# Language-conditioned adapter with layer norm, then expert MLP, both residual

A Trainium2 kernel in raw Bass, and a series of changes to it. Each change is traced through the code, then its result is given.

The kernel keeps the shared MLP weights in SBUF and loops over 16 batches, running the MLP of one batch beside the adapter and layer norm of the next. Each float32 matmul operand is split into float32r `hi` and `lo` tiles, and the tensor engine sums `hi*hi`, `hi*lo` and `lo*hi` in PSUM. GpSimd prepares the weight splits, the reciprocal square root and the residual sums; ScalarE applies Gelu and Relu and writes the `hi` halves of activations; VectorE writes their `lo` halves, the moments and the outputs. The sync engine issues all DMAs. Ordering between engines, and between most dependent instructions of one engine, is by explicit semaphores, most of whose targets grow linearly with the batch number.

## The reference

~~~python
import numpy as np
import jax
import jax.numpy as jnp
def _softmax(x, axis=-1):
    return jax.nn.softmax(x, axis=axis)
def _gelu(x):
    return jax.nn.gelu(x, approximate=True)
def _silu(x):
    return jax.nn.silu(x)
def _sigmoid(x):
    return jax.nn.sigmoid(x)
def _layernorm(x, axis=-1, eps=1e-05):
    m = jnp.mean(x, axis=axis, keepdims=True)
    v = jnp.var(x, axis=axis, keepdims=True)
    return (x - m) / jnp.sqrt(v + eps)
def _scatter_add(tgt, idx, src, axis=0):
    return tgt.at[idx].add(src)
def _segment_sum(src, seg, n):
    return jax.ops.segment_sum(src, seg, n)
kernel_name = 'mk_cond_resid_d2_seqx_r2_c74ad0'
def setup_inputs(seed: int=0):
    np.random.seed(seed)
    _w = jnp.asarray
    def _rec_inputs():
        import jax
        import jax.numpy as jnp
        _rk = jax.random.key(seed)
        x = -7.109e-05 + 0.9999 * jax.random.normal(jax.random.fold_in(_rk, 1), (16, 512, 512), jnp.float32)
        _lenS = 512 - jax.random.randint(jax.random.fold_in(_rk, 7), (16,), 0, max(1, 512 // 4) + 1, jnp.int32)
        _lenS2 = 512 - jax.random.randint(jax.random.fold_in(_rk, 8), (16,), 0, max(1, 512 // 4) + 1, jnp.int32)
        itok_B_0_8 = jax.random.randint(jax.random.fold_in(_rk, 11), (16,), 0, 9, jnp.int32)
        itok_B_0_7 = jax.random.randint(jax.random.fold_in(_rk, 12), (16,), 0, 8, jnp.int32)
        return (x, itok_B_0_8, itok_B_0_7)
    x, itok_B_0_8, itok_B_0_7 = _rec_inputs()
    def _L0_cond_setup():
        import jax, jax.numpy as jnp
        import numpy as np
        LN_EPS = 1e-05
        key = jax.random.key(seed)
        ks = jax.random.split(key, 8)
        B, S, H, A, L = (32, 1024, 512, 128, 10)
        return {'hidden_states': jax.random.normal(ks[0], (B, S, H), dtype=jnp.float32), 'language_ids': jax.random.randint(ks[1], (B,), 0, L, dtype=jnp.int64), 'W1': jax.random.normal(ks[2], (L, H, A), dtype=jnp.float32) * (1.0 / np.sqrt(H)), 'b1': jnp.zeros((L, A), dtype=jnp.float32), 'W2': jax.random.normal(ks[3], (L, A, H), dtype=jnp.float32) * (1.0 / np.sqrt(A)), 'b2': jnp.zeros((L, H), dtype=jnp.float32), 'gamma': jnp.ones((L, H), dtype=jnp.float32), 'beta': jnp.zeros((L, H), dtype=jnp.float32)}
    _L0_cond_all = _L0_cond_setup()
    _L0_cond_in = {k: v for k, v in _L0_cond_all.items() if k in ('W1', 'b1', 'W2', 'b2', 'gamma', 'beta')}
    del _L0_cond_all
    def _L1_cond_setup():
        import jax, jax.numpy as jnp
        import numpy as np
        IN, HID, OUT, PART, E = (512, 2048, 512, 128, 8)
        B, N = (16, 1024)
        key = jax.random.key(seed)
        ks = jax.random.split(key, 8)
        s1 = 1.0 / np.sqrt(IN)
        s2 = 1.0 / np.sqrt(HID)
        return {'x': jax.random.normal(ks[0], (B, N, IN), dtype=jnp.float32), 'indices': jax.random.randint(ks[1], (B,), 0, E, dtype=jnp.int64), 'W1': jax.random.uniform(ks[2], (IN, HID), jnp.float32, -s1, s1), 'b1': jax.random.uniform(ks[3], (HID,), jnp.float32, -s1, s1), 'W2': jax.random.uniform(ks[4], (HID, OUT - PART), jnp.float32, -s2, s2), 'b2': jax.random.uniform(ks[5], (OUT - PART,), jnp.float32, -s2, s2), 'We': jax.random.uniform(ks[6], (E, HID, PART), jnp.float32, -s2, s2), 'be': jax.random.uniform(ks[7], (E, PART), jnp.float32, -s2, s2)}
    _L1_cond_all = _L1_cond_setup()
    _L1_cond_in = {k: v for k, v in _L1_cond_all.items() if k in ('W1', 'b1', 'W2', 'b2', 'We', 'be')}
    del _L1_cond_all
    return {'x': x, 'itok_B_0_8': itok_B_0_8, 'itok_B_0_7': itok_B_0_7, 'L0_cond_W1': _L0_cond_in['W1'], 'L0_cond_b1': _L0_cond_in['b1'], 'L0_cond_W2': _L0_cond_in['W2'], 'L0_cond_b2': _L0_cond_in['b2'], 'L0_cond_gamma': _L0_cond_in['gamma'], 'L0_cond_beta': _L0_cond_in['beta'], 'L1_cond_W1': _L1_cond_in['W1'], 'L1_cond_b1': _L1_cond_in['b1'], 'L1_cond_W2': _L1_cond_in['W2'], 'L1_cond_b2': _L1_cond_in['b2'], 'L1_cond_We': _L1_cond_in['We'], 'L1_cond_be': _L1_cond_in['be']}
def reference(x, itok_B_0_8, itok_B_0_7, L0_cond_W1, L0_cond_b1, L0_cond_W2, L0_cond_b2, L0_cond_gamma, L0_cond_beta, L1_cond_W1, L1_cond_b1, L1_cond_W2, L1_cond_b2, L1_cond_We, L1_cond_be):
    import jax
    import jax.numpy as jnp
    def _L0_cond_ref(hidden_states, language_ids, W1, b1, W2, b2, gamma, beta):
        import jax, jax.numpy as jnp
        import numpy as np
        LN_EPS = 1e-05
        w1 = W1[language_ids]
        w2 = W2[language_ids]
        h = jnp.einsum('bsh,bha->bsa', hidden_states, w1) + b1[language_ids][:, None, :]
        h = jax.nn.relu(h)
        adapted = jnp.einsum('bsa,bah->bsh', h, w2) + b2[language_ids][:, None, :]
        x = hidden_states + adapted
        mean = jnp.mean(x, axis=-1, keepdims=True)
        var = jnp.mean(jnp.square(x - mean), axis=-1, keepdims=True)
        normed = (x - mean) * jax.lax.rsqrt(var + LN_EPS)
        return normed * gamma[language_ids][:, None, :] + beta[language_ids][:, None, :]
    def _L1_cond_ref(x, indices, W1, b1, W2, b2, We, be):
        import jax, jax.numpy as jnp
        import numpy as np
        IN, HID, OUT, PART, E = (512, 2048, 512, 128, 8)
        B, N = (16, 1024)
        h = jax.nn.gelu(jnp.einsum('bni,ih->bnh', x, W1) + b1, approximate=False)
        shared_x = jnp.einsum('bnh,ho->bno', h, W2) + b2
        We_sel = We[indices]
        be_sel = be[indices]
        expert_x = jnp.einsum('bnh,bhp->bnp', h, We_sel) + be_sel[:, None, :]
        return jnp.concatenate([shared_x, expert_x], axis=-1)
    x = x + _L0_cond_ref(x, itok_B_0_8, L0_cond_W1, L0_cond_b1, L0_cond_W2, L0_cond_b2, L0_cond_gamma, L0_cond_beta)
    x = x + _L1_cond_ref(x, itok_B_0_7, L1_cond_W1, L1_cond_b1, L1_cond_W2, L1_cond_b2, L1_cond_We, L1_cond_be)
    return x
_drawn_inputs = setup_inputs
def setup_inputs(seed=0):
    import zlib
    import numpy as np
    out = dict(_drawn_inputs(seed))
    spreads = {'L0_cond_b1': (0.0, 0.1),
     'L0_cond_b2': (0.0, 0.1),
     'L0_cond_gamma': (1.0, 0.2),
     'L0_cond_beta': (0.0, 0.1)}
    factors = {'L1_cond_b1': 8.0, 'L1_cond_b2': 8.0, 'L1_cond_be': 8.0}
    for name, (base, spread) in spreads.items():
        noise = np.random.default_rng([zlib.crc32(name.encode()), seed]).standard_normal(out[name].shape)
        drawn = base * np.exp(spread * noise) if base else spread * noise
        out[name] = jnp.asarray(drawn.astype(out[name].dtype))
    for name, factor in factors.items():
        out[name] = (out[name] * factor).astype(out[name].dtype)
    return out
~~~

## The kernel

This version passes the check below.

~~~python
import numpy as np
import concourse.bass as bass
from concourse import mybir
P = 128
class Batch:
    def __init__(self, reg, offset):
        self.reg, self.offset = reg, offset
    def index(self):
        return self.reg + self.offset
    def count(self, per_batch, extra):
        return self.reg * per_batch + (self.offset * per_batch + extra)
def build(nc, xT, x, lang, expert, a_w1, a_b1, a_w2, a_b2, a_gamma, a_beta,
          m_w1, m_b1, m_w2, m_b2, m_we, m_be, out):
    f32, f32r, i32 = mybir.dt.float32, mybir.dt.float32r, mybir.dt.int32
    ALU, ACT = mybir.AluOpType, mybir.ActivationFunctionType
    EPS = 1e-5
    BATCHES, TOK, D = x.shape
    HID = m_b1.shape[0] * m_b1.shape[1]
    SHARED, PART = m_w2.shape[1], m_we.shape[-1]
    LANGS, EXPERTS = a_w1.shape[0], m_we.shape[0]
    KC = D // P
    TT = TOK // P
    HC = HID // P
    LAG = 2
    PAIRS = HC // 2
    def sb(name, shape, dt=f32):
        return nc.alloc_sbuf_tensor(name, shape, dt)
    w1_hi, w1_lo = (sb(f"w1_{h}", [P, HC, KC, P], f32r) for h in ("hi", "lo"))
    w2_hi, w2_lo = (sb(f"w2_{h}", [P, HC, D], f32r) for h in ("hi", "lo"))
    x1T_hi, x1T_lo = (sb(f"x1T_{h}", [P, KC, TOK], f32r) for h in ("hi", "lo"))
    g_raw = sb("g_raw", [P, 2, TOK])
    g_hi, g_lo = (sb(f"g_{h}", [P, 2, TOK], f32r) for h in ("hi", "lo"))
    x1 = sb("x1", [P, TT, D])
    resid = sb("resid", [P, TT, D])
    expert_raw = sb("expert_raw", [P, 2, 2, PART])
    m_bias = sb("m_bias", [P, D])
    m_b1_sb = sb("m_b1_sb", [P, HC])
    xT_raw = sb("xT_raw", [P, 2, TOK])
    xT_hi, xT_lo = (sb(f"xT_{h}", [P, 2, TOK], f32r) for h in ("hi", "lo"))
    x_sb = sb("x_sb", [P, TT, D])
    u = sb("u", [P, 2, D])
    a_w_raw = sb("a_w_raw", [P, 2, D])
    aw1_hi, aw1_lo = (sb(f"aw1_{h}", [P, KC, P], f32r) for h in ("hi", "lo"))
    aw2_hi, aw2_lo = (sb(f"aw2_{h}", [P, D], f32r) for h in ("hi", "lo"))
    h0_raw = xT_raw[:, 0, :]
    h0_hi, h0_lo = (sb(f"h0_{h}", [P, TOK], f32r) for h in ("hi", "lo"))
    b2_bc, gamma_bc, beta_bc = (sb(n, [P, D]) for n in ("b2_bc", "gamma_bc", "beta_bc"))
    a_b1_sb = sb("a_b1_sb", [P, 1])
    stats = sb("stats", [P, 6])
    mean_var = sb("mean_var", [P, 2, 2])
    var_eps = sb("var_eps", [P, 2])
    rstd = sb("rstd", [P, 2])
    spare = sb("spare", [P, 1])
    ones = sb("ones", [P, 1, 1])
    minus_half = sb("minus_half", [P, 1])
    ident = sb("ident", [P, P])
    w_raw = resid
    up = [nc.alloc_psum_tensor(f"up{n}", [P, TOK], f32) for n in range(2)]
    down = [nc.alloc_psum_tensor(f"down{t}", [P, D], f32) for t in range(TT)]
    aux = [nc.alloc_psum_tensor(f"aux{n}", [P, TOK], f32) for n in range(2)]
    def sem(name):
        return nc.alloc_semaphore(name)
    in_xT = [sem(f"in_xT{n}") for n in range(2)]
    in_x = [sem(f"in_x{t}") for t in range(TT)]
    in_aw = [sem(f"in_aw{n}") for n in range(2)]
    in_vec, in_b1, in_mb, in_const = sem("in_vec"), sem("in_b1"), sem("in_mb"), sem("in_const")
    in_e = [sem(f"in_e{n}") for n in range(2)]
    in_w = [sem(f"in_w{n}") for n in range(4)]
    out_done = [sem(f"out_done{t}") for t in range(TT)]
    pe_up, pe_down, pe_y = sem("pe_up"), sem("pe_down"), sem("pe_y")
    pe_a1, pe_a2, pe_tr = sem("pe_a1"), sem("pe_a2"), sem("pe_tr")
    act_g, act_ghi, act_xhi = sem("act_g"), sem("act_ghi"), sem("act_xhi")
    act_h0, act_h0hi, act_x1hi = sem("act_h0"), sem("act_h0hi"), sem("act_x1hi")
    dve_glo, dve_xlo, dve_h0lo, dve_x1lo = sem("dve_glo"), sem("dve_xlo"), sem("dve_h0lo"), sem("dve_x1lo")
    dve_u, dve_st, dve_mv, dve_var, dve_nrm, dve_out = (
        sem(n) for n in ("dve_u", "dve_st", "dve_mv", "dve_var", "dve_nrm", "dve_out"))
    pool_c, pool_ident, pool_aw, pool_awh = sem("pool_c"), sem("pool_ident"), sem("pool_aw"), sem("pool_awh")
    pool_xb, pool_rstd, pool_gm, pool_x1, pool_res = (
        sem(n) for n in ("pool_xb", "pool_rstd", "pool_gm", "pool_x1", "pool_res"))
    pool_eh, pool_e, pool_wh, pool_w = sem("pool_eh"), sem("pool_e"), sem("pool_wh"), sem("pool_w")
    def raw(ap):
        return ap.bitcast(f32)
    def three_passes(eng, bank, a_hi, a_lo, b_hi, b_lo, first, last):
        eng.matmul(bank, a_hi, b_hi, start=first, stop=False)
        eng.matmul(bank, a_hi, b_lo, start=False, stop=False)
        return eng.matmul(bank, a_lo, b_hi, start=False, stop=last)
    def pe_up_step(eng, i, j):
        if j >= 2:
            eng.wait_ge(act_g, i.count(HC, j - 1))
        eng.wait_ge(pool_w, 2 * j + 1)
        for k in range(KC):
            if j == 0:
                eng.wait_ge(dve_x1lo, i.count(KC, k + 1))
            last = three_passes(eng, up[j % 2][:, :], w1_hi[:, j, k, :], w1_lo[:, j, k, :],
                                x1T_hi[:, k, :], x1T_lo[:, k, :], k == 0, k == KC - 1)
        last.then_inc(pe_up, 1)
    def pe_down_step(eng, i, j):
        if j == 0:
            eng.wait_ge(dve_out, i.count(TT, 0))
        eng.wait_ge(pool_w, 2 * j + 2)
        if j % 2 == 0:
            eng.wait_ge(pool_e, i.count(PAIRS, j // 2 + 1))
        eng.wait_ge(dve_glo, i.count(HC, j + 1))
        for t in range(TT):
            s = slice(t * P, (t + 1) * P)
            last = three_passes(eng, down[t][:, :], g_hi[:, j % 2, s], g_lo[:, j % 2, s],
                                w2_hi[:, j, :], w2_lo[:, j, :], j == 0, j == HC - 1)
            if j == HC - 1:
                last.then_inc(pe_y, 1)
            elif t == TT - 1:
                last.then_inc(pe_down, 1)
    def pe_adapter_up(eng, m, k):
        if k == 0:
            eng.wait_ge(pool_aw, m.count(2, 1))
        eng.wait_ge(dve_xlo, m.count(KC, k + 1))
        three_passes(eng, aux[0][:, :], aw1_hi[:, k, :], aw1_lo[:, k, :], xT_hi[:, k % 2, :],
                     xT_lo[:, k % 2, :], k == 0, k == KC - 1).then_inc(pe_a1, 1)
    def pe_adapter_down(eng, m, t):
        if t == 0:
            eng.wait_ge(pool_aw, m.count(2, 2))
            eng.wait_ge(dve_h0lo, m.count(1, 1))
        if t >= 2:
            eng.wait_ge(dve_u, m.count(TT, t - 1))
        s = slice(t * P, (t + 1) * P)
        three_passes(eng, aux[(t + 1) % 2][:, :], h0_hi[:, s], h0_lo[:, s],
                     aw2_hi[:, :], aw2_lo[:, :], True, True).then_inc(pe_a2, 1)
    def pe_transpose(eng, m, c):
        if c == 0:
            eng.wait_ge(pool_x1, m.count(TT, TT))
        if c >= 2:
            eng.wait_ge(dve_x1lo, m.count(KC, c - 1))
        for t in range(TT):
            last = eng.transpose(aux[(c + 1) % 2][:, t * P:(t + 1) * P],
                                 x1[:, t, c * P:(c + 1) * P], ident[:, :])
        last.then_inc(pe_tr, 1)
    def act_gelu(eng, i, j):
        eng.wait_ge(pe_up, i.count(HC, j + 1))
        eng.wait_ge(dve_glo, i.count(HC, max(j - 1, 0)))
        eng.activation(g_raw[:, j % 2, :], up[j % 2][:, :], ACT.Gelu,
                       bias=m_b1_sb[:, j:j + 1]).then_inc(act_g, 1)
    def act_gelu_hi(eng, i, j):
        eng.wait_ge(act_g, i.count(HC, j + 1))
        if j >= 2:
            eng.wait_ge(pe_down, i.count(HC - 1, j - 1))
        else:
            eng.wait_ge(pe_y, i.count(TT, 0))
        eng.copy(g_hi[:, j % 2, :], g_raw[:, j % 2, :]).then_inc(act_ghi, 1)
    def act_xT_hi(eng, m, k):
        eng.wait_ge(in_xT[k % 2], m.count(16 * KC // 2, 16 * (k // 2 + 1)))
        eng.wait_ge(pe_a1, m.count(KC, max(k - 1, 0)))
        eng.copy(xT_hi[:, k % 2, :], xT_raw[:, k % 2, :]).then_inc(act_xhi, 1)
    def act_relu(eng, m):
        eng.wait_ge(pe_a1, m.count(KC, KC))
        eng.wait_ge(dve_xlo, m.count(KC, KC))
        eng.wait_ge(in_b1, m.count(16, 16))
        eng.activation(h0_raw, aux[0][:, :], ACT.Relu, bias=a_b1_sb[:, 0:1]).then_inc(act_h0, 1)
        eng.wait_ge(act_h0, m.count(1, 1))
        eng.wait_ge(pe_a2, m.count(TT, 0))
        eng.copy(h0_hi[:, :], h0_raw).then_inc(act_h0hi, 1)
    def act_x1T_hi(eng, m, c):
        eng.wait_ge(pe_tr, m.count(KC, c + 1))
        eng.wait_ge(pe_up, m.count(HC, 0))
        eng.copy(x1T_hi[:, c, :], aux[(c + 1) % 2][:, :]).then_inc(act_x1hi, 1)
    def dve_gelu_lo(eng, i, j):
        eng.wait_ge(act_ghi, i.count(HC, j + 1))
        eng.tensor_tensor(g_lo[:, j % 2, :], g_raw[:, j % 2, :], raw(g_hi[:, j % 2, :]),
                          ALU.subtract).then_inc(dve_glo, 1)
    def dve_xT_lo(eng, m, k):
        eng.wait_ge(act_xhi, m.count(KC, k + 1))
        eng.tensor_tensor(xT_lo[:, k % 2, :], xT_raw[:, k % 2, :], raw(xT_hi[:, k % 2, :]),
                          ALU.subtract).then_inc(dve_xlo, 1)
    def dve_relu_lo(eng, m):
        eng.wait_ge(act_h0hi, m.count(1, 1))
        eng.tensor_tensor(h0_lo[:, :], h0_raw, raw(h0_hi[:, :]), ALU.subtract).then_inc(dve_h0lo, 1)
    def dve_x1T_lo(eng, m, c):
        eng.wait_ge(act_x1hi, m.count(KC, c + 1))
        eng.tensor_tensor(x1T_lo[:, c, :], aux[(c + 1) % 2][:, :], raw(x1T_hi[:, c, :]),
                          ALU.subtract).then_inc(dve_x1lo, 1)
    def dve_moments(eng, m, t):
        s = t % 2
        eng.wait_ge(pe_a2, m.count(TT, t + 1))
        eng.wait_ge(pool_xb, m.count(2 * TT, 2 * t + 1))
        eng.tensor_tensor(u[:, s, :], aux[(t + 1) % 2][:, :], u[:, s, :], ALU.add).then_inc(dve_u, 1)
        eng.wait_ge(dve_u, m.count(TT, t + 1))
        eng.bn_stats(stats[:, :], u[:, s, :]).then_inc(dve_st, 1)
        eng.wait_ge(dve_st, m.count(TT, t + 1))
        eng.memset(spare[:, :], 0.0)
        eng.bn_aggr(mean_var[:, s, :], stats[:, :]).then_inc(dve_mv, 1)
        eng.wait_ge(dve_mv, m.count(TT, t + 1))
        eng.tensor_scalar(var_eps[:, s:s + 1], mean_var[:, s, 1:2], EPS, None, ALU.add).then_inc(dve_var, 1)
    def dve_normalise(eng, m, t):
        s = t % 2
        eng.wait_ge(pool_rstd, m.count(TT, t + 1))
        eng.tensor_scalar(u[:, s, :], u[:, s, :], mean_var[:, s, 0:1], rstd[:, s:s + 1],
                          ALU.subtract, ALU.mult).then_inc(dve_nrm, 1)
    def dve_output(eng, i, t):
        eng.wait_ge(pe_y, i.count(TT, t + 1))
        eng.wait_ge(pool_res, i.count(TT, t + 1))
        eng.tensor_tensor(resid[:, t, :], down[t][:, :], resid[:, t, :], ALU.add).then_inc(dve_out, 1)
    def pool_adapter_weights(eng, m, n):
        hi, lo = ((aw1_hi[:, :, :].rearrange("p k n -> p (k n)"), aw1_lo[:, :, :].rearrange("p k n -> p (k n)"))
                  if n == 0 else (aw2_hi[:, :], aw2_lo[:, :]))
        eng.wait_ge(in_aw[n], m.count(16, 16))
        eng.wait_ge(pe_a1 if n == 0 else pe_a2, m.count(KC if n == 0 else TT, 0))
        eng.tensor_tensor(hi, a_w_raw[:, n, :], ones[:, 0, :].to_broadcast([P, D]), ALU.mult).then_inc(pool_awh, 1)
        eng.wait_ge(pool_awh, m.count(2, n + 1))
        eng.tensor_tensor(lo, a_w_raw[:, n, :], raw(hi), ALU.subtract).then_inc(pool_aw, 1)
    def pool_bias(eng, m, t):
        s = t % 2
        eng.wait_ge(in_x[t], m.count(16, 16))
        if t == 0:
            eng.wait_ge(in_vec, m.count(48, 48))
        eng.wait_ge(pool_x1, m.count(TT, max(t - 1, 0)))
        eng.tensor_tensor(u[:, s, :], x_sb[:, t, :], b2_bc[:, :], ALU.add).then_inc(pool_xb, 1)
        eng.wait_ge(pool_xb, m.count(2 * TT, 2 * t + 1))
        eng.tensor_tensor(x_sb[:, t, :], x_sb[:, t, :], beta_bc[:, :], ALU.add).then_inc(pool_xb, 1)
    def pool_rsqrt(eng, m, t):
        s = t % 2
        eng.wait_ge(dve_var, m.count(TT, t + 1))
        eng.wait_ge(dve_nrm, m.count(TT, max(t - 1, 0)))
        eng.tensor_tensor(rstd[:, s:s + 1], var_eps[:, s:s + 1], minus_half[:, :], ALU.pow).then_inc(pool_rstd, 1)
    def pool_finish(eng, m, t, has_last):
        s = t % 2
        eng.wait_ge(dve_nrm, m.count(TT, t + 1))
        eng.tensor_tensor(u[:, s, :], u[:, s, :], gamma_bc[:, :], ALU.mult).then_inc(pool_gm, 1)
        eng.wait_ge(pool_gm, m.count(TT, t + 1))
        eng.wait_ge(pool_xb, m.count(2 * TT, 2 * t + 2))
        if has_last:
            eng.wait_ge(pool_res, m.count(TT, 0))
        eng.wait_ge(pe_tr, m.count(KC, 0))
        eng.tensor_tensor(x1[:, t, :], u[:, s, :], x_sb[:, t, :], ALU.add).then_inc(pool_x1, 1)
    def pool_residual(eng, i, t):
        eng.wait_ge(pool_x1, i.count(TT, TT))
        eng.wait_ge(in_mb, i.count(16, 32))
        eng.wait_ge(out_done[t], i.count(16, 0))
        eng.tensor_tensor(resid[:, t, :], x1[:, t, :], m_bias[:, :], ALU.add).then_inc(pool_res, 1)
    def pool_expert(eng, m, p, has_last):
        js, cols = slice(2 * p, 2 * p + 2), slice(SHARED, D)
        eng.wait_ge(in_e[p % 2], m.count(16 * PAIRS // 2, 16 * (p // 2 + 1)))
        if has_last:
            last = Batch(m.reg, m.offset - 1)
            if p < PAIRS - 1:
                eng.wait_ge(pe_down, last.count(HC - 1, 2 * p + 2))
            else:
                eng.wait_ge(pe_y, last.count(TT, TT))
        eng.tensor_tensor(w2_hi[:, js, cols], expert_raw[:, p % 2, :, :], ones[:, :, :].to_broadcast([P, 2, PART]), ALU.mult).then_inc(pool_eh, 1)
        eng.wait_ge(pool_eh, m.count(PAIRS, p + 1))
        eng.tensor_tensor(w2_lo[:, js, cols], expert_raw[:, p % 2, :, :], raw(w2_hi[:, js, cols]),
                          ALU.subtract).then_inc(pool_e, 1)
    def pool_weights(eng, j, n):
        slot = (2 * j + n) % 4
        if n == 0:
            src = w_raw[:, slot, :]
            hi, lo = (w[:, j, :, :].rearrange("p k n -> p (k n)") for w in (w1_hi, w1_lo))
        else:
            src = w_raw[:, slot, 0:SHARED]
            hi, lo = (w[:, j, 0:SHARED] for w in (w2_hi, w2_lo))
        eng.wait_ge(in_w[slot], 16 * ((2 * j + n) // 4 + 1))
        eng.tensor_copy(hi, src).then_inc(pool_wh, 1)
        eng.wait_ge(pool_wh, 2 * j + n + 1)
        eng.tensor_tensor(lo, src, raw(hi), ALU.subtract).then_inc(pool_w, 1)
    def load_xT(eng, m, k):
        if k < 2:
            eng.wait_ge(dve_xlo, m.count(KC, 0))
            if k == 0:
                eng.wait_ge(dve_h0lo, m.count(1, 0))
        else:
            eng.wait_ge(dve_xlo, m.count(KC, k - 1))
        eng.dma_start(xT_raw[:, k % 2, :], xT[m.index(), k, :, :]).then_inc(in_xT[k % 2], 16)
    def load_layer0(eng, m, language):
        eng.wait_ge(pool_aw, m.count(2, 0))
        eng.dma_start(a_w_raw[:, 0, :], a_w1[language, :, :]).then_inc(in_aw[0], 16)
        eng.dma_start(a_w_raw[:, 1, :], a_w2[language, :, :]).then_inc(in_aw[1], 16)
        eng.wait_ge(act_h0, m.count(1, 0))
        eng.dma_start(a_b1_sb[:, :], a_b1[language, :, :]).then_inc(in_b1, 16)
        eng.wait_ge(pool_x1, m.count(TT, 0))
        for dst, src in ((b2_bc, a_b2), (gamma_bc, a_gamma), (beta_bc, a_beta)):
            eng.dma_start(dst[:, :], src[language, :, :].to_broadcast([P, D])).then_inc(in_vec, 16)
        for t in range(TT):
            eng.dma_start(x_sb[:, t, :], x[m.index(), t * P:(t + 1) * P, :]).then_inc(in_x[t], 16)
    def load_expert(eng, m, expert_id, p):
        eng.wait_ge(pool_e, m.count(PAIRS, max(p - 1, 0)))
        eng.dma_start(expert_raw[:, p % 2, :, :], m_we[expert_id, p, :, :, :]).then_inc(in_e[p % 2], 16)
    def load_expert_bias(eng, m, expert_id):
        eng.wait_ge(pool_res, m.count(TT, 0))
        eng.dma_start(m_bias[:, SHARED:D], m_be[expert_id, :, :].to_broadcast([P, PART])).then_inc(in_mb, 16)
    def store(eng, i, t):
        eng.wait_ge(dve_out, i.count(TT, t + 1))
        eng.dma_start(out[i.index(), t * P:(t + 1) * P, :], resid[:, t, :]).then_inc(out_done[t], 16)
    def ids(eng, m):
        language = eng.value_load(lang[0:1, bass.ds(m.index(), 1)], min_val=0, max_val=LANGS - 1)
        expert_id = eng.value_load(expert[0:1, bass.ds(m.index(), 1)], min_val=0, max_val=EXPERTS - 1)
        return language, expert_id
    XT, A1, RELU, A2, LN = 1, 2, 6, 7, 8
    def pe_iteration(eng, i, m):
        for j in range(HC):
            pe_up_step(eng, i, j)
            if m:
                if A1 <= j < A1 + KC:
                    pe_adapter_up(eng, m, j - A1)
                if A2 <= j < A2 + TT:
                    pe_adapter_down(eng, m, j - A2)
                if j >= HC - 2:
                    pe_transpose(eng, m, j - (HC - 2))
            if j >= LAG:
                pe_down_step(eng, i, j - LAG)
        pe_down_step_order = range(HC - LAG, HC)
        for j in pe_down_step_order:
            if m and j == HC - LAG:
                pe_transpose(eng, m, 2)
            if m and j == HC - LAG + 1:
                pe_transpose(eng, m, 3)
            pe_down_step(eng, i, j)
    def act_iteration(eng, i, m):
        for j in range(HC):
            act_gelu(eng, i, j)
            if m and XT <= j < XT + KC:
                act_xT_hi(eng, m, j - XT)
            if m and j == RELU:
                act_relu(eng, m)
            act_gelu_hi(eng, i, j)
        if m:
            for c in range(KC):
                act_x1T_hi(eng, m, c)
    def dve_iteration(eng, i, m):
        for j in range(HC):
            if m:
                if XT <= j < XT + KC:
                    dve_xT_lo(eng, m, j - XT)
                if j == RELU:
                    dve_relu_lo(eng, m)
                if LN < j <= LN + TT:
                    dve_normalise(eng, m, j - LN - 1)
                if LN <= j < LN + TT:
                    dve_moments(eng, m, j - LN)
            dve_gelu_lo(eng, i, j)
        if m:
            for c in range(KC):
                dve_x1T_lo(eng, m, c)
        for t in range(TT):
            dve_output(eng, i, t)
    def pool_iteration(eng, i, m):
        for t in range(TT):
            pool_residual(eng, i, t)
        if not m:
            return
        for j in range(HC):
            if j < 2:
                pool_adapter_weights(eng, m, j)
            if j in (2, 3):
                pool_bias(eng, m, j - 2)
            if LN < j <= LN + TT:
                t = j - LN - 1
                pool_finish(eng, m, t, True)
                if t + 2 < TT:
                    pool_bias(eng, m, t + 2)
            if LN <= j < LN + TT:
                pool_rsqrt(eng, m, j - LN)
            if j >= 4 and j % 2 == 0:
                pool_expert(eng, m, (j - 4) // 2, True)
        for p in range((HC - 4) // 2, PAIRS):
            pool_expert(eng, m, p, True)
    def sp_iteration(eng, i, m):
        if m:
            language, expert_id = ids(eng, m)
            load_xT(eng, m, 0)
            load_xT(eng, m, 1)
            load_layer0(eng, m, language)
            load_expert(eng, m, expert_id, 0)
            load_expert(eng, m, expert_id, 1)
            load_expert_bias(eng, m, expert_id)
            load_xT(eng, m, 2)
            load_xT(eng, m, 3)
            for p in range(2, PAIRS):
                load_expert(eng, m, expert_id, p)
        for t in range(TT):
            store(eng, i, t)
    def run(eng, iteration):
        with eng.Fori(0, BATCHES - 1) as reg:
            iteration(eng, Batch(reg, 0), Batch(reg, 1))
        iteration(eng, Batch(0, BATCHES - 1), None)
    first = Batch(0, 0)
    block_ctx = nc.Block()
    with block_ctx as block:
        @block.sync
        def _(eng):
            language, expert_id = ids(eng, first)
            load_xT(eng, first, 0)
            load_xT(eng, first, 1)
            load_layer0(eng, first, language)
            load_xT(eng, first, 2)
            load_xT(eng, first, 3)
            for j in range(HC):
                for n in range(2):
                    v = 2 * j + n
                    if v >= 4:
                        eng.wait_ge(pool_w, v - 3)
                    if n == 0:
                        eng.dma_start(w_raw[:, v % 4, :], m_w1[j, :, :]).then_inc(in_w[v % 4], 16)
                    else:
                        eng.dma_start(w_raw[:, v % 4, 0:SHARED], m_w2[j * P:(j + 1) * P, :]).then_inc(in_w[v % 4], 16)
                if j % 2 == 0:
                    load_expert(eng, first, expert_id, j // 2)
                if j == 0:
                    eng.dma_start(m_b1_sb[:, :], m_b1).then_inc(in_const, 16)
                    eng.dma_start(m_bias[:, 0:SHARED], m_b2.to_broadcast([P, SHARED])).then_inc(in_mb, 16)
                    load_expert_bias(eng, first, expert_id)
            run(eng, sp_iteration)
            for t in range(TT):
                eng.wait_ge(out_done[t], 16 * BATCHES)
        @block.tensor
        def _(eng):
            for k in range(KC):
                pe_adapter_up(eng, first, k)
            for t in range(TT):
                pe_adapter_down(eng, first, t)
            eng.wait_ge(pool_ident, 1)
            for c in range(KC):
                pe_transpose(eng, first, c)
            run(eng, pe_iteration)
        @block.scalar
        def _(eng):
            for k in range(KC):
                act_xT_hi(eng, first, k)
            act_relu(eng, first)
            for c in range(KC):
                act_x1T_hi(eng, first, c)
            eng.wait_ge(in_const, 16)
            run(eng, act_iteration)
        @block.vector
        def _(eng):
            for k in range(KC):
                dve_xT_lo(eng, first, k)
            dve_relu_lo(eng, first)
            for t in range(TT + 1):
                if t > 0:
                    dve_normalise(eng, first, t - 1)
                if t < TT:
                    dve_moments(eng, first, t)
            for c in range(KC):
                dve_x1T_lo(eng, first, c)
            run(eng, dve_iteration)
        @block.gpsimd
        def _(eng):
            eng.memset(minus_half[:, :], -0.5).then_inc(pool_c, 1)
            eng.memset(ident[:, :], 0.0).then_inc(pool_c, 1)
            eng.memset(ones[:, :, :], 1.0).then_inc(pool_c, 1)
            eng.wait_ge(pool_c, 3)
            eng.affine_select(out=ident[:, :], in_=ident[:, :], compare_op=ALU.not_equal, fill=1.0,
                              base=0, pattern=[[-1, P]], channel_multiplier=1).then_inc(pool_ident, 1)
            pool_adapter_weights(eng, first, 0)
            pool_adapter_weights(eng, first, 1)
            pool_bias(eng, first, 0)
            pool_bias(eng, first, 1)
            for t in range(TT + 1):
                if t > 0:
                    pool_finish(eng, first, t - 1, False)
                    if t + 1 < TT:
                        pool_bias(eng, first, t + 1)
                if t < TT:
                    pool_rsqrt(eng, first, t)
            for j in range(HC):
                pool_weights(eng, j, 0)
                pool_weights(eng, j, 1)
                if j % 2 == 0:
                    pool_expert(eng, first, j // 2, False)
            eng.wait_ge(pool_w, 2 * HC)
            run(eng, pool_iteration)
def kernel(x, itok_B_0_8, itok_B_0_7, L0_cond_W1, L0_cond_b1, L0_cond_W2, L0_cond_b2,
           L0_cond_gamma, L0_cond_beta, L1_cond_W1, L1_cond_b1, L1_cond_W2, L1_cond_b2,
           L1_cond_We, L1_cond_be):
    import concourse.bacc as bacc
    from concourse.bass_utils import run_bass_kernel_spmd
    B, S, D = x.shape
    L, _, A = L0_cond_W1.shape
    HID = L1_cond_W1.shape[1]
    E, _, PART = L1_cond_We.shape
    KC, HC = D // P, HID // P
    c = np.ascontiguousarray
    arrays = {
        "xT": c(np.asarray(x).transpose(0, 2, 1).reshape(B, KC, P, S)),
        "x": c(x),
        "lang": c(np.asarray(itok_B_0_8).reshape(1, B)),
        "expert": c(np.asarray(itok_B_0_7).reshape(1, B)),
        "a_w1": c(np.asarray(L0_cond_W1).reshape(L, KC, P, A).transpose(0, 2, 1, 3).reshape(L, P, KC * A)),
        "a_b1": c(np.asarray(L0_cond_b1).reshape(L, A, 1)),
        "a_w2": c(L0_cond_W2),
        "a_b2": c(np.asarray(L0_cond_b2).reshape(L, 1, D)),
        "a_gamma": c(np.asarray(L0_cond_gamma).reshape(L, 1, D)),
        "a_beta": c(np.asarray(L0_cond_beta).reshape(L, 1, D)),
        "m_w1": c(np.asarray(L1_cond_W1).reshape(KC, P, HC, P).transpose(2, 1, 0, 3).reshape(HC, P, KC * P)),
        "m_b1": c(np.asarray(L1_cond_b1).reshape(HC, P).T),
        "m_w2": c(L1_cond_W2),
        "m_b2": c(np.asarray(L1_cond_b2).reshape(1, D - PART)),
        "m_we": c(np.asarray(L1_cond_We).reshape(E, HC // 2, 2, P, PART).transpose(0, 1, 3, 2, 4)),
        "m_be": c(np.asarray(L1_cond_be).reshape(E, 1, PART)),
    }
    nc = bacc.Bacc("TRN2", target_bir_lowering=False, num_devices=1, dynamic_dma_scratch_size=256)
    args = [nc.dram_tensor(n, a.shape, mybir.dt.from_np(a.dtype), kind="ExternalInput").ap()
            for n, a in arrays.items()]
    out = nc.dram_tensor("out", (B, S, D), mybir.dt.float32, kind="ExternalOutput").ap()
    build(nc, *args, out)
    return run_bass_kernel_spmd(nc, [arrays], core_ids=[0]).results[0]["out"]
~~~

## The check

Each version is built for the chip and then run in the instruction-level simulator with its race detector on. The run must end, and the outputs must be finite and agree with the reference within bounds. A version can fail by a data race (a PSUM bank conflict among them), a semaphore race, a deadlock, NaN or inf, wrong values, a read of memory that it has not written, or a refusal by the build. The simulator fills memory that was never written with NaN and refuses most reads of bytes that still belong to an earlier tile.

## Change 1, to the kernel above

~~~diff
--- before.py
+++ after.py
@@ -202,7 +202,7 @@
                   if n == 0 else (aw2_hi[:, :], aw2_lo[:, :]))
         eng.wait_ge(in_aw[n], m.count(16, 16))
         eng.wait_ge(pe_a1 if n == 0 else pe_a2, m.count(KC if n == 0 else TT, 0))
-        eng.tensor_tensor(hi, a_w_raw[:, n, :], ones[:, 0, :].to_broadcast([P, D]), ALU.mult).then_inc(pool_awh, 1)
+        eng.tensor_copy(hi, a_w_raw[:, n, :]).then_inc(pool_awh, 1)
         eng.wait_ge(pool_awh, m.count(2, n + 1))
         eng.tensor_tensor(lo, a_w_raw[:, n, :], raw(hi), ALU.subtract).then_inc(pool_aw, 1)
     def pool_bias(eng, m, t):
~~~

In `pool_adapter_weights` the multiplication of `a_w_raw` by a broadcast of `ones` becomes a `tensor_copy` into `hi`. Two things are to be checked: whether `tensor_copy` rounds the float32 source to the float32r values that the matmuls and the `lo` subtraction need, and whether `pool_awh` still reaches `m.count(2, n + 1)` only once `hi` is written.

`hi` is `aw1_hi` flattened to [128, 512] for n = 0 and `aw2_hi` for n = 1, both allocated `f32r`; the source `a_w_raw[:, n, :]` is float32 of the same shape. The factor 1.0 left every value as it was, so the rounding belonged to the store into float32r, and the copy stores the same values into the same tile. `eng.tensor_copy(hi, src)` in `pool_weights` is this instruction on this engine with these dtypes. The subtraction reads the stored bits through `raw(hi)`, so `lo` is the remainder of what the matmuls read as `hi`.

`.then_inc(pool_awh, 1)` sits on the copy, and nothing else raises `pool_awh`. Batch 0 makes 1 and 2 against waits for 1 and 2; the next batch makes 3 and 4 against 2 + 1 and 2 + 2. The Trainium skill's page "GPSIMD Engine Reference" states that an instruction completes only when the writes of all eight cores have landed. The subtraction therefore finds all of `hi` written, and the tensor engine waits on `pool_aw`, which the subtraction raises.

Verdict: it passes the check.

Result: the version passed the check.

## Change 2, to the kernel above

~~~diff
--- before.py
+++ after.py
@@ -243,7 +243,7 @@
                 eng.wait_ge(pe_down, last.count(HC - 1, 2 * p + 2))
             else:
                 eng.wait_ge(pe_y, last.count(TT, TT))
-        eng.tensor_tensor(w2_hi[:, js, cols], expert_raw[:, p % 2, :, :], ones[:, :, :].to_broadcast([P, 2, PART]), ALU.mult).then_inc(pool_eh, 1)
+        eng.tensor_copy(w2_hi[:, js, cols], expert_raw[:, p % 2, :, :]).then_inc(pool_eh, 1)
         eng.wait_ge(pool_eh, m.count(PAIRS, p + 1))
         eng.tensor_tensor(w2_lo[:, js, cols], expert_raw[:, p % 2, :, :], raw(w2_hi[:, js, cols]),
                           ALU.subtract).then_inc(pool_e, 1)
~~~

In `pool_expert` the multiplication of `expert_raw` by a broadcast of `ones` becomes a `tensor_copy` into the expert columns of `w2_hi`. Two things are to be checked: whether the strided slice `w2_hi[:, js, cols]` and `expert_raw[:, p % 2, :, :]` match element for element, and whether the copy rounds to float32r so that `w2_hi` plus `w2_lo` still represents the weight.

`w2_hi` is [128, 16, 512], `js` is `slice(2 * p, 2 * p + 2)` and `cols` runs from 384 to 512, so the destination is [128, 2, 128] with a step of 512 between its two blocks. `expert_raw[:, p % 2, :, :]` is [128, 2, 128] as well. Element (a, b) goes to chunk 2p + a, column 384 + b, and the host's `transpose(0, 1, 3, 2, 4)` of `m_we` puts hidden chunk 2p + a at index a. The copy places each weight where the multiplication placed it.

The destination is allocated `f32r` and the source is float32, the dtypes that `eng.tensor_copy(hi, src)` in `pool_weights` already takes on this engine. Multiplying by 1.0 changed no value, so the store alone did the rounding, and it still does.

The copy carries `.then_inc(pool_eh, 1)`: counts 1 to 8 in batch 0 meet waits for p + 1. Only then does the subtraction read `raw(w2_hi[:, js, cols])`, the stored bits, so `w2_lo` holds the remainder. The waits on `pe_down` and `pe_y` ahead of the overwrite are untouched.

Verdict: it passes the check.

Result: the version passed the check.

## Change 3, to the kernel above

~~~diff
--- before.py
+++ after.py
@@ -464,7 +464,6 @@
                 pool_weights(eng, j, 1)
                 if j % 2 == 0:
                     pool_expert(eng, first, j // 2, False)
-            eng.wait_ge(pool_w, 2 * HC)
             run(eng, pool_iteration)
 def kernel(x, itok_B_0_8, itok_B_0_7, L0_cond_W1, L0_cond_b1, L0_cond_W2, L0_cond_b2,
            L0_cond_gamma, L0_cond_beta, L1_cond_W1, L1_cond_b1, L1_cond_W2, L1_cond_b2,
~~~

The change removes the GpSimd wait for `pool_w` to reach `2 * HC` that stands between the weight preparation and `run(eng, pool_iteration)`. Two things are to be checked: whether every DMA into `w_raw` has landed before `pool_residual` writes the same bytes as `resid`, and whether the last `pool_weights` reads of `w_raw` are ordered before those writes by what remains.

`w_raw = resid` makes the two names one buffer. The sync engine fills it with 32 DMAs, eight per slot, each from the fifth on behind a wait for `pool_w` at `v - 3`. The last four `pool_weights` calls wait for 16 * 8 = 128 on their `in_w[slot]`, so every load has landed.

The last call, j = 15 and n = 1, uses slot 31 % 4 = 3. Its copy raises `pool_wh` to 32; its subtraction waits for that, reads `w_raw[:, 3, 0:SHARED]` and raises `pool_w` to 32. On the first trip `pool_residual` waits for `pool_x1` at 4, `in_mb` at 32 and `out_done[t]` at 0, and none of these counts that subtraction. The wait on `pool_wh` covers the stream through the copy, hence slots 0 to 2. At t = 3 the write of `resid[:, 3, :]` is unordered against the subtraction's read: a data race.

By the Trainium skill's page "GPSIMD Engine Reference", each Q7 core finishes its share of its own 16 partitions before starting the next instruction, so on a chip the read would likely still come before the write; the detector nevertheless asks for a semaphore between the two.

Verdict: it fails with a data race.

Result: the version failed with a data race.

~~~text
RaceCondition: Single-core race (core 0)
WRITE(resid) without proper synchronization with prior op READ(resid) which is Pool instruction #113, but this WRITE is only synchronized with Pool instructions through #112.
Prior Instruction I-2423 :  PL TensorTensor wait:S[pool_wh]>=32 out=[dt.float32r@w2_lo_set+7680:[[8192, 128], [1, 384]]] in=[dt.float32@resid_set+1536:[[2048, 128], [1, 384]], dt.float32@w2_hi_set+7680:[[8192, 128], [1, 384]]] op=AluOpType.subtract  update:S[pool_w]++1
Current Instruction I-2452 :  PL TensorTensor wait:S[out_done3]>=R[Pool_tmp_2434] out=[dt.float32@resid_set+1536:[[2048, 128], [1, 512]]] in=[dt.float32@x1_set+1536:[[2048, 128], [1, 512]], dt.float32@m_bias_set:[[512, 128], [1, 512]]] op=AluOpType.add  update:S[pool_res]++1
~~~
